# A change to a kernel

A Trainium2 kernel in raw Bass. Each change is traced through the code before it is run; then its result is given, and at the end why.

## The inputs

From the reference program:

~~~python
kernel_name = 'mk_prb_d1_jaxref_r8_842d31'
_drawn_inputs = setup_inputs
def setup_inputs(seed: int=0):
    np.random.seed(seed)
    _w = jnp.asarray
    def _L0_attn_setup():
        import jax, jax.numpy as jnp
        import numpy as np
        HIDDEN = 128
        NUM_HEADS = 16
        HEAD_DIM = 64
        NUM_KV_HEADS = 4
        def _xavier(key, out_dim, in_dim):
            limit = jnp.sqrt(6.0 / (in_dim + out_dim)).astype(jnp.float32)
            return jax.random.uniform(key, (out_dim, in_dim), jnp.float32, -limit, limit)
        key = jax.random.key(seed)
        kx, kq, kk, kv, ko = jax.random.split(key, 5)
        return {'hidden_states': jax.random.normal(kx, (2, 256, HIDDEN), jnp.float32), 'Wq': _xavier(kq, NUM_HEADS * HEAD_DIM, HIDDEN), 'Wk': _xavier(kk, NUM_KV_HEADS * HEAD_DIM, HIDDEN), 'Wv': _xavier(kv, NUM_KV_HEADS * HEAD_DIM, HIDDEN), 'Wo': _xavier(ko, HIDDEN, NUM_HEADS * HEAD_DIM)}
    _L0_attn_in = _L0_attn_setup()
    def _L0_ffn_setup():
        import jax, jax.numpy as jnp
        import numpy as np
        D, FF, E, K = (128, 128, 8, 2)
        B, S = (4, 128)
        def _gelu(x):
            return jax.nn.gelu(x, approximate=False)
        key = jax.random.key(seed)
        ks = jax.random.split(key, 12)
        s = 0.02
        return {'x': jax.random.normal(ks[0], (B, S, D), jnp.float32), 'gate_w': jax.random.normal(ks[1], (D, E), jnp.float32) * s, 'gate_b': jnp.zeros((E,), jnp.float32), 'sw1': jax.random.normal(ks[2], (D, FF), jnp.float32) * s, 'sb1': jnp.zeros((FF,), jnp.float32), 'sw2': jax.random.normal(ks[3], (FF, D), jnp.float32) * s, 'sb2': jnp.zeros((D,), jnp.float32), 'w1': jax.random.normal(ks[4], (E, D, FF), jnp.float32) * s, 'b1': jnp.zeros((E, FF), jnp.float32), 'w2': jax.random.normal(ks[5], (E, FF, D), jnp.float32) * s, 'b2': jnp.zeros((E, D), jnp.float32)}
    _L0_ffn_in = _L0_ffn_setup()
    _d = {'L0_attn_hidden_states': _L0_attn_in['hidden_states'], 'L0_attn_Wq': _L0_attn_in['Wq'], 'L0_attn_Wk': _L0_attn_in['Wk'], 'L0_attn_Wv': _L0_attn_in['Wv'], 'L0_attn_Wo': _L0_attn_in['Wo'], 'L0_ffn_gate_w': _L0_ffn_in['gate_w'], 'L0_ffn_gate_b': _L0_ffn_in['gate_b'], 'L0_ffn_sw1': _L0_ffn_in['sw1'], 'L0_ffn_sb1': _L0_ffn_in['sb1'], 'L0_ffn_sw2': _L0_ffn_in['sw2'], 'L0_ffn_sb2': _L0_ffn_in['sb2'], 'L0_ffn_w1': _L0_ffn_in['w1'], 'L0_ffn_b1': _L0_ffn_in['b1'], 'L0_ffn_w2': _L0_ffn_in['w2'], 'L0_ffn_b2': _L0_ffn_in['b2']}
    _x0 = _d['L0_attn_hidden_states']
    _d['L0_attn_hidden_states'] = jax.random.normal(jax.random.fold_in(jax.random.key(seed), 1), (1, 2048, 128), dtype=_x0.dtype)
    del _x0
    return _d
def setup_inputs(seed=0):
    import zlib
    import numpy as np
    out = dict(_drawn_inputs(seed))
    spreads = {'L0_ffn_gate_b': (0.0, 0.51),
     'L0_ffn_sb1': (0.0, 0.755),
     'L0_ffn_sb2': (0.0, 0.1),
     'L0_ffn_b1': (0.0, 0.8),
     'L0_ffn_b2': (0.0, 0.361)}
    factors = {'L0_ffn_gate_w': 2.872, 'L0_ffn_w1': 8.0, 'L0_ffn_w2': 8.0}
    for name, (base, spread) in spreads.items():
        noise = np.random.default_rng([zlib.crc32(name.encode()), seed]).standard_normal(out[name].shape)
        drawn = base * np.exp(spread * noise) if base else spread * noise
        out[name] = jnp.asarray(drawn.astype(out[name].dtype))
    for name, factor in factors.items():
        out[name] = (out[name] * factor).astype(out[name].dtype)
    return out
~~~

## The kernel

This version passes the check below.

~~~python
import concourse.bass as bass
from concourse import mybir
from contextlib import ExitStack
P = 128
S = 2048
D = 128
HD = 64
KV = 4
REP = 4
H = KV * REP
E = 8
NE = E + 1
NT = S // P
CH = 4
NC = NT // CH
W = CH * P
EPS = 1e-5
SCALE = HD ** -0.5
NEG = -1e30
NG = NT * KV
NQ = 4
NP = 10
NST = 3
LAG = 3
PAIR = 2
SUM = 3
LONG = 5
GROUPS = [(g // KV, g % KV) for g in range(NG)]
UNITS = [(g, i, qt - i) for g, (qt, kv) in enumerate(GROUPS) for i in range(qt + 1)]
FIRST = [next(u for u, x in enumerate(UNITS) if x[0] == g) for g in range(NG)]
COUNT = [qt + 1 for qt, _ in GROUPS]
LAST = [FIRST[g] + COUNT[g] - 1 for g in range(NG)]
NU = len(UNITS)
SLACK = [min([10] + [FIRST[n] + LAG - LAST[g] for n in (g + 2,) if n < NG]) for g in range(NG)]
TAIL = {5: (3, 4, 5, 5), 6: (3, 4, 5, 6), 7: (3, 5, 6, 7), 8: (4, 5, 7, 8), 9: (4, 6, 7, 9), 10: (4, 6, 8, 10)}
DEN, REC, DIV, PROJ = ([LAST[g] + TAIL[SLACK[g]][k] for g in range(NG)] for k in range(4))
END = PROJ[-1] + 1
def behind(u, lag):
    for v in (u, u - lag):
        if 0 <= v < NU and (v == u) == (COUNT[UNITS[v][0]] < LONG):
            return v
    return None
def max_chunks(g):
    left, at, out = COUNT[g] * P, 0, []
    while left:
        w = min(left, W)
        if left - w == P:
            w -= P
        out.append((at, w))
        at, left = at + w, left - w
    return out
def max_steps(g):
    return [("M", g, h, c) for h in range(REP) for c in range(len(max_chunks(g)))]
def steps_in(g):
    m = max_steps(g + 2) if g + 2 < NG else []
    r = [("R", g + 1, 0, 0)] if g + 1 < NG else []
    q = [("Q", g + 3, 0, 0)] if g + 3 < NG else []
    a, b = len(m) // 4, 3 * len(m) // 4
    return m[:a] + r + m[a:b] + q + m[b:]
def steps_of(u):
    g, i, _ = UNITS[u]
    s, n = steps_in(g), COUNT[g]
    return s[len(s) * i // n:len(s) * (i + 1) // n]
def later_q(u):
    out = []
    if u and COUNT[UNITS[u - 1][0]] >= LONG:
        out += [s for s in steps_of(u - 1) if s[0] == "Q"]
    if COUNT[UNITS[u][0]] < LONG:
        out += [s for s in steps_of(u) if s[0] == "Q"]
    return out
EARLY = {7: [("C", 0, 0, 0)], 8: [("C", 1, 0, 0)], 10: [("C", 2, 0, 0)], 12: [("C", 3, 0, 0)],
         18: [("Q", 0, 0, 0)], 20: [("Q", 1, 0, 0)], 22: [("Q", 2, 0, 0)],
         24: max_steps(0), 27: [("R", 0, 0, 0)], 28: max_steps(1)}
NF = NC * NE
STREAM = [s for n in range(NF) for s in EARLY.get(n, [])] + [s for u in range(NU) for s in steps_of(u)]
MORDER = {s: n for n, s in enumerate(x for x in STREAM if x[0] == "M")}
def role(u):
    g, i, _ = UNITS[u]
    n = COUNT[g]
    if i == 0:
        return "only" if n == 1 else "wait"
    if i == 1:
        return "second"
    if i % 3 == 2:
        return "single" if i == n - 1 else "left"
    return "right" if i % 3 == 0 else "single"
def count(roles):
    out, n = [], 0
    for u in range(NU):
        n += role(u) in roles
        out.append(n)
    return out
ADDS = count(("only", "second", "right", "single"))
PAIRS = count(("right",))
RIGHTS = [u for u in range(NU) if role(u) == "right"]
def layer(nc, x, wqT, wkT, wvT, woT, gw, gb, b1T, w1, sw1, w2, sw2, b2, sb2, out):
    f32, f32r = mybir.dt.float32, mybir.dt.float32r
    ALU, ACT, AX = mybir.AluOpType, mybir.ActivationFunctionType, mybir.AxisListType
    ctx = ExitStack()
    with ctx:
        def sb(name, shape, dt=f32):
            return ctx.enter_context(nc.sbuf_tensor(name, shape, dt))
        def sem(name):
            return ctx.enter_context(nc.semaphore(name))
        wq_sb = sb("wq_sb", [P, H * HD])
        wk_sb = sb("wk_sb", [P, KV * HD])
        wv_sb = sb("wv_sb", [P, KV * HD])
        wo_sb = sb("wo_sb", [P, H // 2, D])
        gw_sb = sb("gw_sb", [P, E])
        gb_sb = sb("gb_sb", [1, E])
        w1_sb = sb("w1_sb", [P, NE, D])
        w2_sb = sb("w2_sb", [P, NE, D])
        b1_sb = sb("b1_sb", [P, NE])
        b2_sb = sb("b2_sb", [NE, D])
        ident = sb("ident", [P, P])
        negident = sb("negident", [P, P])
        ones = sb("ones", [P, P])
        ones_r = sb("ones_r", [P, HD + 1], f32r)
        causal = sb("causal", [P, W])
        x_sb = sb("x_sb", [P, NT, D])
        xn = sb("xn", [P, NT, D])
        xnT = sb("xnT", [P, S])
        stats = sb("stats", [P, NT, 6])
        mv = sb("mv", [P, NT, 2])
        vare = sb("vare", [P, NT])
        std = sb("std", [P, NT])
        r0 = sb("r0", [P, NT])
        r1 = sb("r1", [P, NT])
        rstd = sb("rstd", [P, NT])
        k_hl = sb("k_hl", [P, KV, S], f32r)
        k_h1 = sb("k_h1", [HD + 1, KV, S], f32r)
        v_sb = sb("v_sb", [P, NT, KV * HD])
        lg = sb("lg", [P, NT, E])
        gmax = sb("gmax", [P, NT])
        gexp = sb("gexp", [P, NT, E])
        gsum = sb("gsum", [P, NT])
        grec = sb("grec", [P, NT])
        gp = sb("gp", [P, NT, 2 * E])
        top = sb("top", [P, NT, E])
        rest = sb("rest", [P, NT, 2 * E])
        comb = sb("comb", [P, NT, NE])
        combT = sb("combT", [NE, S])
        hT = sb("hT", [P, 3, W])
        yacc = xn
        q_hh = sb("q_hh", [P, NQ, W], f32r)
        q_lm = sb("q_lm", [HD + 1, NQ, W], f32r)
        part = sb("part", [P, 2, REP, 4])
        gmx = sb("gmx", [P, 2, REP])
        diag = sb("diag", [P, 2, W], f32r)
        junk = sb("junk", [P, W])
        pT = sb("pT", [P, NP, W])
        acc = sb("acc", [P, 2, W])
        pair = sb("pair", [P, 2, W])
        logd = sb("logd", [P, W // 2])
        guess = sb("guess", [P, 2, W // 2])
        dr = sb("dr", [P, W // 2])
        minus = sb("minus", [P, W // 2])
        on = sb("on", [P, 2, W // 2])
        bank = [ctx.enter_context(nc.psum_tensor(f"bank{n}", [P, W], f32)) for n in range(8)]
        PRE, ST, OD, MISC = bank[0:2], bank[2:5], bank[5:7], bank[7]
        HB, YB = bank[2:5], bank[5:7]
        x_in = [sem(f"x_in{c}") for c in range(NC)]
        wkv_in, gate_in, w1_in, w2_in, wq_in, wo_in = map(sem, ("wkv_in", "gate_in", "w1_in", "w2_in", "wq_in", "wo_in"))
        consts, kdup, masked, summed = map(
            sem, ("consts", "kdup", "masked", "summed"))
        ln_step, xn_ready, kl_ready, gate_step, comb_ready, y_added = map(
            sem, ("ln_step", "xn_ready", "kl_ready", "gate_step", "comb_ready", "y_added"))
        ql_ready, pre_used, max_ready, paired, newton, on_ready, att_added = map(
            sem, ("ql_ready", "pre_used", "max_ready", "paired", "newton", "on_ready", "att_added"))
        diag_ready = sem("diag_ready")
        std_ready, xnT_ready, kh_ready, v_ready, gexp_ready, h_ready = map(
            sem, ("std_ready", "xnT_ready", "kh_ready", "v_ready", "gexp_ready", "h_ready"))
        combT_ready, qh_ready, q_twice, row_ready, exp_ready, logd_ready, guess_ready = map(
            sem, ("combT_ready", "qh_ready", "q_twice", "row_ready", "exp_ready", "logd_ready", "guess_ready"))
        xT_done, k_done, v_done, lg_done, cT_done, h_done, y_done = map(
            sem, ("xT_done", "k_done", "v_done", "lg_done", "cT_done", "h_done", "y_done"))
        q_done, pre_done, row_done, st_done, pv_done, den_done, out_done = map(
            sem, ("q_done", "pre_done", "row_done", "st_done", "pv_done", "den_done", "out_done"))
        stored = sem("stored")
        def half(ap, r):
            return ap.rearrange("p (a r q) -> p r a q", a=2, r=2)[:, r]
        def pairs(ap):
            return ap.rearrange("p (a q) -> p a q", a=2)
        block = ctx.enter_context(nc.Block())
        @block.sync
        def _(sp):
            for c in range(NC):
                sp.dma_start(x_sb[:, CH * c:CH * c + CH, :],
                             x[W * c:W * c + W, :].rearrange("(t p) d -> p t d", p=P)).then_inc(x_in[c], 16)
            sp.dma_start(w1_sb[:, 0:E, :], w1.rearrange("e d f -> d e f")).then_inc(w1_in, 16)
            sp.dma_start(w1_sb[:, E, :], sw1).then_inc(w1_in, 16)
            sp.dma_start(b1_sb[:, :], b1T).then_inc(w1_in, 16)
            sp.dma_start(wo_sb[:, :, :], woT).then_inc(wo_in, 16)
            for t in range(NT):
                sp.wait_ge(att_added, KV * (t + 1))
                sp.dma_start(out[P * t:P * t + P, :], yacc[:, t, :]).then_inc(stored, 16)
            sp.wait_ge(stored, 16 * NT)
        @block.gpsimd
        def _(pool):
            pool.memset(ident[:, :], 0.0).then_inc(consts, 1)
            pool.memset(negident[:, :], 0.0).then_inc(consts, 1)
            pool.memset(ones[:, :], 1.0).then_inc(consts, 1)
            pool.memset(ones_r[:, :].bitcast(f32), 1.0).then_inc(consts, 1)
            pool.memset(causal[:, :], 0.0).then_inc(consts, 1)
            pool.memset(gp[:, :, :], -1.0).then_inc(consts, 1)
            pool.memset(comb[:, :, E:NE], 1.0).then_inc(consts, 1)
            pool.wait_ge(consts, 7)
            pool.memset(k_h1[HD:HD + 1, :, :].bitcast(f32), 1.0).then_inc(consts, 1)
            pool.wait_ge(consts, 8)
            pool.affine_select(out=ident[:, :], in_=ident[:, :], compare_op=ALU.not_equal, fill=1.0, base=0,
                               pattern=[[-1, P]], channel_multiplier=1).then_inc(consts, 1)
            pool.affine_select(out=negident[:, :], in_=negident[:, :], compare_op=ALU.not_equal, fill=-1.0, base=0,
                               pattern=[[-1, P]], channel_multiplier=1).then_inc(consts, 1)
            pool.affine_select(out=causal[:, W - P:W], in_=causal[:, W - P:W], compare_op=ALU.is_ge, fill=NEG, base=0,
                               pattern=[[-1, P]], channel_multiplier=1).then_inc(consts, 1)
            for n in range(2 * NC):
                c, p = n // 2, n % 2
                pool.wait_ge(kh_ready, 2 * n + 2)
                pool.tensor_copy(k_h1[0:HD, 2 * p:2 * p + 2, W * c:W * c + W],
                                 k_hl[0:HD, 2 * p:2 * p + 2, W * c:W * c + W]).then_inc(kdup, 1)
            def add(u):
                g, what = UNITS[u][0], role(u)
                here, total = pT[:, u % NP, :], acc[:, g % 2, :]
                if what == "right":
                    pool.wait_ge(paired, PAIRS[u])
                else:
                    pool.wait_ge(exp_ready, u + 1)
                if what in ("only", "second"):
                    pool.wait_ge(masked, g + 1)
                    if g >= 2:
                        pool.wait_ge(den_done, g - 1)
                if what == "only":
                    pool.tensor_copy(total, here).then_inc(summed, 1)
                elif what == "second":
                    pool.tensor_tensor(total, pT[:, (u - 1) % NP, :], here, ALU.add).then_inc(summed, 1)
                elif what in ("right", "single"):
                    pool.wait_ge(summed, ADDS[u - 1])
                    pool.tensor_tensor(total, total, pair[:, PAIRS[u] % 2, :] if what == "right" else here,
                                       ALU.add).then_inc(summed, 1)
            for u in range(NU + SUM):
                for v in (u - 1, u):
                    if 0 <= v < NU and UNITS[v][1] == 0 and (v == u) == (COUNT[UNITS[v][0]] < LONG):
                        pool.wait_ge(exp_ready, v + 1)
                        p = pT[:, v % NP, :].rearrange("p (h q) -> p h q", h=REP)
                        pool.affine_select(out=p, in_=p, compare_op=ALU.is_ge, fill=0.0, base=0,
                                           pattern=[[0, REP], [1, P]], channel_multiplier=-1).then_inc(masked, 1)
                v = behind(u, SUM)
                if v is not None:
                    add(v)
        @block.scalar
        def _(act):
            act.dma_start(wk_sb[:, :], wkT).then_inc(wkv_in, 16)
            act.dma_start(wv_sb[:, :], wvT).then_inc(wkv_in, 16)
            act.dma_start(gw_sb[:, :], gw).then_inc(gate_in, 16)
            act.dma_start(gb_sb[:, :], gb).then_inc(gate_in, 16)
            act.dma_start(w2_sb[:, 0:E, :], w2.rearrange("e f d -> f e d")).then_inc(w2_in, 16)
            act.dma_start(w2_sb[:, E, :], sw2).then_inc(w2_in, 16)
            act.dma_start(b2_sb[0:E, :], b2).then_inc(w2_in, 16)
            act.dma_start(b2_sb[E:NE, :], sb2).then_inc(w2_in, 16)
            act.dma_start(wq_sb[:, :], wqT).then_inc(wq_in, 16)
            act.wait_ge(ln_step, 3)
            nc.scalar.activation(std[:, :], vare[:, :], ACT.Sqrt).then_inc(std_ready, 1)
            for c in range(NC):
                act.wait_ge(xT_done, c + 1)
                nc.scalar.activation(xnT[:, W * c:W * c + W], bank[c % 2][:, :], ACT.Copy).then_inc(xnT_ready, 1)
                for p in range(2):
                    n = 2 * c + p
                    act.wait_ge(k_done, n + 1)
                    for r in range(2):
                        nc.scalar.activation(k_hl[0:HD, 2 * p + r, W * c:W * c + W],
                                             bank[2 + p][HD * r:HD * r + HD, :], ACT.Copy).then_inc(kh_ready, 1)
                for m in range(2):
                    n = 2 * c + m
                    act.wait_ge(v_done, n + 1)
                    nc.scalar.activation(v_sb[:, 2 * n:2 * n + 2, :],
                                         bank[4 + m][:, :].rearrange("p (t d) -> p t d", t=2),
                                         ACT.Copy).then_inc(v_ready, 1)
            act.wait_ge(gate_step, 2)
            nc.scalar.activation(gexp[:, :, :], lg[:, :, :], ACT.Exp).then_inc(gexp_ready, 1)
            def prepare(step):
                kind, g, h, c = step
                if kind == "C":
                    act.wait_ge(cT_done, g + 1)
                    nc.scalar.activation(combT[:, W * g:W * g + W], MISC[0:NE, :], ACT.Copy).then_inc(combT_ready, 1)
                if kind == "Q":
                    act.wait_ge(q_done, g + 1)
                    if g >= NQ:
                        act.wait_ge(st_done, LAST[g - NQ] + 1)
                    for r in range(2):
                        nc.scalar.activation(half(q_hh[0:HD, g % NQ, :], r),
                                             pairs(MISC[HD * r:HD * r + HD, 0:2 * P]), ACT.Copy).then_inc(qh_ready, 1)
                    act.wait_ge(qh_ready, 2 * (g + 1))
                    nc.scalar.activation(q_hh[HD:P, g % NQ, :], q_hh[0:HD, g % NQ, :].bitcast(f32),
                                         ACT.Copy).then_inc(q_twice, 1)
                if kind == "R":
                    act.wait_ge(row_done, g + 1)
                    if g >= NQ:
                        act.wait_ge(st_done, LAST[g - NQ] + 1)
                    nc.scalar.activation(q_lm[HD:HD + 1, g % NQ, :], MISC[HD:HD + 1, :], ACT.Copy).then_inc(row_ready, 1)
            def build_diag(g):
                act.wait_ge(max_ready, g + 1)
                if g >= 2:
                    act.wait_ge(row_done, g - 1)
                for h in range(REP):
                    last = nc.scalar.activation(diag[:, g % 2, P * h:P * h + P], negident[:, :], ACT.Copy,
                                                scale=gmx[:, g % 2, h:h + 1])
                last.then_inc(diag_ready, 1)
            act.wait_ge(w1_in, 48)
            for n in range(NF):
                act.wait_ge(h_done, n + 1)
                if n >= 3:
                    act.wait_ge(y_done, n - 2)
                nc.scalar.activation(hT[:, n % 3, :], HB[n % 3][:, :], ACT.Gelu,
                                     bias=b1_sb[:, n % NE:n % NE + 1]).then_inc(h_ready, 1)
                for s in EARLY.get(n, []):
                    prepare(s)
                    if s[0] == "M" and s in (max_steps(0)[-1], max_steps(1)[-1]):
                        build_diag(s[1])
            nc.scalar.preload_act_table_set("natural_log_exp_and_others")
            for u in range(END):
                for g in range(NG):
                    if REC[g] == u:
                        act.wait_ge(den_done, g + 1)
                        if g:
                            act.wait_ge(guess_ready, g)
                        nc.scalar.activation(logd[:, :], OD[g % 2][:, W // 2:W], ACT.Ln).then_inc(logd_ready, 1)
                        act.wait_ge(logd_ready, g + 1)
                        if g >= 2:
                            act.wait_ge(newton, 2 * (g - 1))
                        nc.scalar.activation(guess[:, g % 2, :], logd[:, :], ACT.Exp, scale=-1.0).then_inc(guess_ready, 1)
                if u >= NU:
                    continue
                act.wait_ge(st_done, u + 1)
                if u >= NP:
                    act.wait_ge(pv_done, u - NP + 1)
                    v = u - NP
                    what = role(v)
                    if what in ("left", "right"):
                        act.wait_ge(paired, PAIRS[v + 1] if what == "left" else PAIRS[v])
                    else:
                        act.wait_ge(summed, ADDS[v + 1] if what == "wait" else ADDS[v])
                nc.scalar.activation(pT[:, u % NP, :], ST[u % NST][:, :], ACT.Exp, scale=SCALE).then_inc(exp_ready, 1)
                g, i, _ = UNITS[u]
                if 1 <= g < NG - 1 and i == (COUNT[g] >= LONG):
                    build_diag(g + 1)
                for s in steps_of(u):
                    prepare(s)
        @block.vector
        def _(dve):
            for c in range(NC):
                dve.wait_ge(x_in[c], 16)
                for t in range(CH * c, CH * c + CH):
                    last = nc.vector.bn_stats(stats[:, t, :], x_sb[:, t, :])
            last.then_inc(ln_step, 1)
            dve.wait_ge(ln_step, 1)
            for t in range(NT):
                last = nc.vector.bn_aggr(mv[:, t, :], stats[:, t, :])
            last.then_inc(ln_step, 1)
            dve.wait_ge(ln_step, 2)
            nc.vector.tensor_scalar(vare[:, :], mv[:, :, 1], EPS, None, ALU.add).then_inc(ln_step, 1)
            dve.wait_ge(ln_step, 3)
            dve.wait_ge(std_ready, 1)
            nc.vector.reciprocal(r0[:, :], std[:, :]).then_inc(ln_step, 1)
            dve.wait_ge(ln_step, 4)
            nc.vector.tensor_tensor(r1[:, :], r0[:, :], r0[:, :], ALU.mult).then_inc(ln_step, 1)
            dve.wait_ge(ln_step, 5)
            nc.vector.tensor_tensor(rstd[:, :], r1[:, :], vare[:, :], ALU.mult).then_inc(ln_step, 1)
            dve.wait_ge(ln_step, 6)
            nc.vector.tensor_scalar(r1[:, :], rstd[:, :], -0.5, 1.5, ALU.mult, ALU.add).then_inc(ln_step, 1)
            dve.wait_ge(ln_step, 7)
            nc.vector.tensor_tensor(rstd[:, :], r0[:, :], r1[:, :], ALU.mult).then_inc(ln_step, 1)
            dve.wait_ge(ln_step, 8)
            for c in range(NC):
                for t in range(CH * c, CH * c + CH):
                    last = nc.vector.tensor_scalar(xn[:, t, :], x_sb[:, t, :], mv[:, t, 0:1], rstd[:, t:t + 1],
                                                   ALU.subtract, ALU.mult)
                last.then_inc(xn_ready, 1)
            for n in range(2 * NC):
                c, p = n // 2, n % 2
                dve.wait_ge(kh_ready, 2 * n + 2)
                for r in range(2):
                    k = 2 * p + r
                    last = nc.vector.tensor_tensor(k_hl[HD:P, k, W * c:W * c + W], bank[2 + p][HD * r:HD * r + HD, :],
                                                   k_hl[0:HD, k, W * c:W * c + W].bitcast(f32), ALU.subtract)
                last.then_inc(kl_ready, 1)
            dve.wait_ge(lg_done, 1)
            logits = bank[6][:, 0:NT * E].rearrange("p (t e) -> p t e", t=NT)
            nc.vector.reduce_max(gmax[:, :], logits, AX.X).then_inc(gate_step, 1)
            dve.wait_ge(gate_step, 1)
            nc.vector.tensor_tensor(lg[:, :, :], logits, gmax[:, :, None].broadcast_to([P, NT, E]),
                                    ALU.subtract).then_inc(gate_step, 1)
            dve.wait_ge(gexp_ready, 1)
            nc.vector.reduce_sum(gsum[:, :], gexp[:, :, :], AX.X).then_inc(gate_step, 1)
            dve.wait_ge(gate_step, 3)
            nc.vector.reciprocal(grec[:, :], gsum[:, :]).then_inc(gate_step, 1)
            dve.wait_ge(gate_step, 4)
            dve.wait_ge(consts, 8)
            nc.vector.tensor_tensor(gp[:, :, 0:E], gexp[:, :, :], grec[:, :, None].broadcast_to([P, NT, E]),
                                    ALU.mult).then_inc(gate_step, 1)
            dve.wait_ge(gate_step, 5)
            for t in range(NT):
                last = nc.vector.max(top[:, t, :], gp[:, t, 0:E])
            last.then_inc(gate_step, 1)
            dve.wait_ge(gate_step, 6)
            nc.vector.memset(top[:, :, 2:E], -1.0).then_inc(gate_step, 1)
            dve.wait_ge(gate_step, 7)
            for t in range(NT):
                last = nc.vector.match_replace(rest[:, t, :], top[:, t, :], gp[:, t, :], 0.0)
            last.then_inc(gate_step, 1)
            dve.wait_ge(gate_step, 8)
            nc.vector.tensor_tensor(comb[:, :, 0:E], gp[:, :, 0:E], rest[:, :, 0:E], ALU.subtract).then_inc(comb_ready, 1)
            dve.wait_ge(comb_ready, 1)
            def prepare_q(step):
                kind, g, h, c = step
                if kind == "Q":
                    dve.wait_ge(qh_ready, 2 * (g + 1))
                    if g >= NQ:
                        dve.wait_ge(st_done, LAST[g - NQ] + 1)
                    for r in range(2):
                        nc.vector.tensor_tensor(half(q_lm[0:HD, g % NQ, :], r),
                                                pairs(MISC[HD * r:HD * r + HD, 0:2 * P]),
                                                half(q_hh[0:HD, g % NQ, :].bitcast(f32), r),
                                                ALU.subtract).then_inc(ql_ready, 1)
            def prepare(step):
                kind, g, h, c = step
                if kind == "M":
                    n, chunks = MORDER[step], max_chunks(g)
                    at, w = chunks[c]
                    dve.wait_ge(pre_done, n + 1)
                    if h == 0 and c == 0 and g >= 2:
                        dve.wait_ge(max_ready, g - 1)
                    src, dst = PRE[n % 2][:, 0:w], part[:, g % 2, h, c:c + 1]
                    if c < len(chunks) - 1:
                        nc.vector.reduce_max(dst, src, AX.X).then_inc(pre_used, 1)
                    else:
                        dve.wait_ge(pre_used, n)
                        nc.vector.tensor_tensor_reduce(out=junk[:, 0:w], in0=src, in1=causal[:, W - w:W], scale=1.0,
                                                       scalar=NEG, op0=ALU.add, op1=ALU.max,
                                                       accum_out=dst).then_inc(pre_used, 1)
                    if h == REP - 1 and c == len(chunks) - 1:
                        dve.wait_ge(pre_used, n + 1)
                        if g >= 2:
                            dve.wait_ge(diag_ready, g - 1)
                        nc.vector.reduce_max(gmx[:, g % 2, :], part[:, g % 2, :, 0:len(chunks)],
                                             AX.X).then_inc(max_ready, 1)
            dve.wait_ge(consts, 11)
            for n in range(NF + 1):
                if n:
                    m = n - 1
                    c, e = m // NE, m % NE
                    dve.wait_ge(y_done, m + 1)
                    if m:
                        dve.wait_ge(y_added, m)
                    for t in range(CH):
                        tile = CH * c + t
                        last = nc.vector.scalar_tensor_tensor(
                            out=yacc[:, tile, :], in0=YB[m % 2][:, P * t:P * t + P], scalar=comb[:, tile, e:e + 1],
                            in1=x_sb[:, tile, :] if e == 0 else yacc[:, tile, :], op0=ALU.mult, op1=ALU.add)
                    last.then_inc(y_added, 1)
                for s in EARLY.get(n, []):
                    prepare_q(s)
                    prepare(s)
            dve.wait_ge(y_added, NF)
            for u in range(END):
                v = behind(u, PAIR)
                if v is not None and role(v) == "right":
                    dve.wait_ge(exp_ready, v + 1)
                    if PAIRS[v] > 2:
                        dve.wait_ge(summed, ADDS[RIGHTS[PAIRS[v] - 3]])
                    nc.vector.tensor_tensor(pair[:, PAIRS[v] % 2, :], pT[:, (v - 1) % NP, :], pT[:, v % NP, :],
                                            ALU.add).then_inc(paired, 1)
                for g in range(NG):
                    if DIV[g] == u:
                        dve.wait_ge(guess_ready, g + 1)
                        r = guess[:, g % 2, :]
                        nc.vector.tensor_tensor(dr[:, :], OD[g % 2][:, W // 2:W], r, ALU.mult).then_inc(newton, 1)
                        dve.wait_ge(newton, 2 * g + 1)
                        nc.vector.scalar_tensor_tensor(out=minus[:, :], in0=dr[:, :], scalar=2.0, in1=r,
                                                       op0=ALU.subtract, op1=ALU.mult).then_inc(newton, 1)
                        dve.wait_ge(newton, 2 * g + 2)
                        if g >= 2:
                            dve.wait_ge(out_done, g - 1)
                        nc.vector.scalar_tensor_tensor(out=on[:, g % 2, :], in0=OD[g % 2][:, 0:W // 2], scalar=-1.0,
                                                       in1=minus[:, :], op0=ALU.mult, op1=ALU.mult).then_inc(on_ready, 1)
                for g in range(NG):
                    if PROJ[g] == u:
                        qt = GROUPS[g][0]
                        dve.wait_ge(out_done, g + 1)
                        if g:
                            dve.wait_ge(att_added, g)
                        nc.vector.tensor_tensor(yacc[:, qt, :], OD[g % 2][:, 0:D], yacc[:, qt, :],
                                                ALU.add).then_inc(att_added, 1)
                if u < NU:
                    for s in steps_of(u):
                        prepare(s)
                    for s in later_q(u):
                        prepare_q(s)
        @block.tensor
        def _(pe):
            mm = nc.tensor.matmul
            pe.wait_ge(consts, 11)
            def transpose_x(c):
                pe.wait_ge(xn_ready, c + 1)
                if c >= 2:
                    pe.wait_ge(xnT_ready, c - 1)
                for t in range(CH):
                    last = nc.tensor.transpose(bank[c % 2][:, P * t:P * t + P], xn[:, CH * c + t, :], ident[:, :])
                last.then_inc(xT_done, 1)
            transpose_x(0)
            pe.wait_ge(wkv_in, 32)
            pe.wait_ge(gate_in, 32)
            for c in range(NC):
                if c + 1 < NC:
                    transpose_x(c + 1)
                pe.wait_ge(xnT_ready, c + 1)
                cols = xnT[:, W * c:W * c + W]
                for p in range(2):
                    if c:
                        pe.wait_ge(kl_ready, 2 * (c - 1) + p + 1)
                    mm(bank[2 + p][:, :], wk_sb[:, P * p:P * p + P], cols, start=True, stop=True).then_inc(k_done, 1)
                for m in range(2):
                    if c:
                        pe.wait_ge(v_ready, 2 * (c - 1) + m + 1)
                    for t in range(2):
                        tile = CH * c + 2 * m + t
                        last = mm(bank[4 + m][:, t * KV * HD:(t + 1) * KV * HD], xnT[:, P * tile:P * tile + P],
                                  wv_sb[:, :], start=True, stop=True)
                    last.then_inc(v_done, 1)
                for tile in range(CH * c, CH * c + CH):
                    dst = bank[6][:, E * tile:E * tile + E]
                    mm(dst, xnT[:, P * tile:P * tile + P], gw_sb[:, :], start=True, stop=False)
                    last = mm(dst, ones[0:1, :], gb_sb[:, :], start=False, stop=True)
            last.then_inc(lg_done, 1)
            def prepare(step):
                kind, g, h, c = step
                if kind == "C":
                    if g == 0:
                        pe.wait_ge(comb_ready, 1)
                    else:
                        pe.wait_ge(combT_ready, g)
                    for t in range(CH):
                        last = nc.tensor.transpose(MISC[0:NE, P * t:P * t + P], comb[:, CH * g + t, :], ident[:, :])
                    last.then_inc(cT_done, 1)
                if kind == "Q":
                    qt, kv = GROUPS[g]
                    pe.wait_ge(combT_ready, NC)
                    if g:
                        pe.wait_ge(ql_ready, 2 * g)
                    if g >= 3:
                        pe.wait_ge(row_ready, g - 1)
                    if g == 0:
                        pe.wait_ge(wq_in, 16)
                    for a in range(2):
                        pair = 2 * kv + a
                        last = mm(MISC[:, P * a:P * a + P], wq_sb[:, P * pair:P * pair + P],
                                  xnT[:, P * qt:P * qt + P], start=True, stop=True)
                    last.then_inc(q_done, 1)
                if kind == "M":
                    n = MORDER[step]
                    at, w = max_chunks(g)[c]
                    if h == 0 and c == 0:
                        pe.wait_ge(qh_ready, 2 * (g + 1))
                        pe.wait_ge(kdup, 2 * NC)
                    if n >= 2:
                        pe.wait_ge(pre_used, n - 1)
                    mm(PRE[n % 2][:, 0:w], q_hh[0:HD, g % NQ, P * h:P * h + P],
                       k_h1[0:HD, GROUPS[g][1], at:at + w], start=True, stop=True).then_inc(pre_done, 1)
                if kind == "R":
                    pe.wait_ge(diag_ready, g + 1)
                    pe.wait_ge(ql_ready, 2 * min(max(g + 2, 3), NG))
                    mm(MISC[0:HD + 1, :], ones_r[:, :], diag[:, g % 2, :], start=True, stop=True).then_inc(row_done, 1)
            pe.wait_ge(kl_ready, 2 * NC)
            pe.wait_ge(v_ready, 2 * NC)
            pe.wait_ge(gate_step, 2)
            pe.wait_ge(w1_in, 48)
            pe.wait_ge(w2_in, 64)
            for n in range(NF + 1):
                if n < NF:
                    c, e = n // NE, n % NE
                    if n >= 3:
                        pe.wait_ge(h_ready, n - 2)
                    mm(HB[n % 3][:, :], w1_sb[:, e, :], xnT[:, W * c:W * c + W], start=True,
                       stop=True).then_inc(h_done, 1)
                if n:
                    m = n - 1
                    c, e = m // NE, m % NE
                    pe.wait_ge(h_ready, m + 1)
                    if m >= 2:
                        pe.wait_ge(y_added, m - 1)
                    if e == E:
                        pe.wait_ge(combT_ready, c + 1)
                    for t in range(CH):
                        dst = YB[m % 2][:, P * t:P * t + P]
                        last = mm(dst, hT[:, m % 3, P * t:P * t + P], w2_sb[:, e, :], start=True, stop=e < E)
                        if e == E:
                            last = mm(dst, combT[:, P * (CH * c + t):P * (CH * c + t) + P], b2_sb[:, :], start=False,
                                      stop=True)
                    last.then_inc(y_done, 1)
                for s in EARLY.get(n, []):
                    prepare(s)
            pe.wait_ge(h_ready, NF)
            pe.wait_ge(y_added, NF)
            pe.wait_ge(wo_in, 16)
            for u in range(END):
                if u < NU:
                    g, i, j = UNITS[u]
                    kv = GROUPS[g][1]
                    if i == 0:
                        pe.wait_ge(q_twice, g + 1)
                        pe.wait_ge(ql_ready, 2 * (g + 1))
                        pe.wait_ge(row_ready, g + 1)
                    if u >= NST:
                        pe.wait_ge(exp_ready, u - NST + 1)
                    dst, keys = ST[u % NST][:, :], slice(P * j, P * j + P)
                    mm(dst, k_hl[:, kv, keys], q_hh[:, g % NQ, :], start=True, stop=False)
                    mm(dst, k_h1[:, kv, keys], q_lm[:, g % NQ, :], start=False, stop=True).then_inc(st_done, 1)
                for g in range(NG):
                    if PROJ[g] == u:
                        pe.wait_ge(on_ready, g + 1)
                        for a in range(2):
                            last = mm(OD[g % 2][:, 0:D], on[:, g % 2, P * a:P * a + P],
                                      wo_sb[:, 2 * GROUPS[g][1] + a, :], start=a == 0, stop=a == 1)
                        last.then_inc(out_done, 1)
                if 0 <= u - LAG < NU:
                    v = u - LAG
                    g, i, j = UNITS[v]
                    kv = GROUPS[g][1]
                    if i == 0:
                        pe.wait_ge(masked, g + 1)
                        if g >= 2:
                            pe.wait_ge(att_added, g - 1)
                    pe.wait_ge(exp_ready, v + 1)
                    for r in range(2):
                        last = mm(OD[g % 2][HD * r:HD * r + HD, 0:W // 2], v_sb[:, j, HD * kv:HD * kv + HD],
                                  pT[:, v % NP, W // 2 * r:W // 2 * (r + 1)], start=i == 0, stop=i == COUNT[g] - 1)
                    last.then_inc(pv_done, 1)
                for g in range(NG):
                    if DEN[g] == u:
                        pe.wait_ge(summed, ADDS[LAST[g]])
                        for r in range(2):
                            last = mm(OD[g % 2][HD * r:HD * r + HD, W // 2:W], ones[:, 0:HD],
                                      acc[:, g % 2, W // 2 * r:W // 2 * (r + 1)], start=True, stop=True)
                        last.then_inc(den_done, 1)
                if u < NU:
                    for s in steps_of(u):
                        prepare(s)
def kernel(L0_attn_hidden_states, L0_attn_Wq, L0_attn_Wk, L0_attn_Wv, L0_attn_Wo, L0_ffn_gate_w, L0_ffn_gate_b,
           L0_ffn_sw1, L0_ffn_sb1, L0_ffn_sw2, L0_ffn_sb2, L0_ffn_w1, L0_ffn_b1, L0_ffn_w2, L0_ffn_b2):
    import numpy as np
    import concourse.bacc as bacc
    from concourse import mybir as mb
    from concourse.bass_utils import run_bass_kernel_spmd
    def a(v):
        return np.asarray(v)
    wo = a(L0_attn_Wo).T.reshape(KV, 2, 2, HD, D).transpose(1, 3, 0, 2, 4).reshape(P, H // 2, D)
    laid = {
        "x": a(L0_attn_hidden_states).reshape(S, D), "wqT": a(L0_attn_Wq).T, "wkT": a(L0_attn_Wk).T,
        "wvT": a(L0_attn_Wv).T, "woT": wo, "gw": a(L0_ffn_gate_w), "gb": a(L0_ffn_gate_b).reshape(1, E),
        "b1T": np.concatenate([a(L0_ffn_b1), a(L0_ffn_sb1)[None]]).T, "w1": a(L0_ffn_w1), "sw1": a(L0_ffn_sw1),
        "w2": a(L0_ffn_w2), "sw2": a(L0_ffn_sw2), "b2": a(L0_ffn_b2), "sb2": a(L0_ffn_sb2).reshape(1, D),
    }
    nc = bacc.Bacc("TRN2", target_bir_lowering=False, num_devices=1)
    arrays, args = {}, []
    for name, v in laid.items():
        v = np.ascontiguousarray(v)
        arrays[f"in_{name}"] = v
        args.append(nc.dram_tensor(f"in_{name}", v.shape, mb.dt.from_np(v.dtype), kind="ExternalInput").ap())
    out = nc.dram_tensor("out", (S, D), mb.dt.float32, kind="ExternalOutput").ap()
    layer(nc, *args, out)
    r = run_bass_kernel_spmd(nc, [arrays], core_ids=[0])
    return r.results[0]["out"].reshape(1, S, D)
~~~

## The check

Each version is built for the chip and then run in the instruction-level simulator with its race detector on. The run must end, and the outputs must be finite and agree with the reference within bounds. A version can fail by a data race, a semaphore race, a deadlock, NaN or inf, wrong values, a read of memory that it has not written, or a refusal by the build. The simulator fills memory that was never written with NaN and refuses most reads of bytes that still belong to an earlier tile. The race detector takes semaphore waits and drains, with what follows from them, as order. Queue order serves between TensorE's matmuls and transposes, except in the row-tile case below; on another engine it does not order a compute instruction's write after an earlier compute instruction's read, whatever the distance. It also counts as data races, when nothing orders them, two engines on one PSUM bank and 32-partition quadrant, reads included; two matmuls from different row tiles of one tiling mode into one bank and quadrant; and two Pool instructions in which different Q7 cores both read or both write the same 16 partitions, the cores being counted from each operand's start partition. A wait on an engine's compute instruction covers its earlier compute instructions. Most reads of SBUF or PSUM bytes last written under another tensor's name are refused, padding included.

## Change 1, to the kernel above

~~~diff
--- before.py
+++ after.py
@@ -22,10 +22,11 @@
 NP = 10
 NST = 3
 LAG = 3
-PAIR = 2
-SUM = 3
-LONG = 5
-GROUPS = [(g // KV, g % KV) for g in range(NG)]
+PAIR = 1
+SUM = 2
+SHORT = 16
+ASCENDING = [(g // KV, g % KV) for g in range(NG)]
+GROUPS = [x for pair in zip(ASCENDING[SHORT:2 * SHORT], ASCENDING[:SHORT]) for x in pair] + ASCENDING[2 * SHORT:]
 UNITS = [(g, i, qt - i) for g, (qt, kv) in enumerate(GROUPS) for i in range(qt + 1)]
 FIRST = [next(u for u, x in enumerate(UNITS) if x[0] == g) for g in range(NG)]
 COUNT = [qt + 1 for qt, _ in GROUPS]
@@ -35,11 +36,7 @@
 TAIL = {5: (3, 4, 5, 5), 6: (3, 4, 5, 6), 7: (3, 5, 6, 7), 8: (4, 5, 7, 8), 9: (4, 6, 7, 9), 10: (4, 6, 8, 10)}
 DEN, REC, DIV, PROJ = ([LAST[g] + TAIL[SLACK[g]][k] for g in range(NG)] for k in range(4))
 END = PROJ[-1] + 1
-def behind(u, lag):
-    for v in (u, u - lag):
-        if 0 <= v < NU and (v == u) == (COUNT[UNITS[v][0]] < LONG):
-            return v
-    return None
+assert all(x == sorted(x) for x in (DEN, REC, DIV, PROJ))
 def max_chunks(g):
     left, at, out = COUNT[g] * P, 0, []
     while left:
@@ -61,16 +58,9 @@
     g, i, _ = UNITS[u]
     s, n = steps_in(g), COUNT[g]
     return s[len(s) * i // n:len(s) * (i + 1) // n]
-def later_q(u):
-    out = []
-    if u and COUNT[UNITS[u - 1][0]] >= LONG:
-        out += [s for s in steps_of(u - 1) if s[0] == "Q"]
-    if COUNT[UNITS[u][0]] < LONG:
-        out += [s for s in steps_of(u) if s[0] == "Q"]
-    return out
 EARLY = {7: [("C", 0, 0, 0)], 8: [("C", 1, 0, 0)], 10: [("C", 2, 0, 0)], 12: [("C", 3, 0, 0)],
          18: [("Q", 0, 0, 0)], 20: [("Q", 1, 0, 0)], 22: [("Q", 2, 0, 0)],
-         24: max_steps(0), 27: [("R", 0, 0, 0)], 28: max_steps(1)}
+         23: max_steps(0), 27: [("R", 0, 0, 0)], 28: max_steps(1)}
 NF = NC * NE
 STREAM = [s for n in range(NF) for s in EARLY.get(n, [])] + [s for u in range(NU) for s in steps_of(u)]
 MORDER = {s: n for n, s in enumerate(x for x in STREAM if x[0] == "M")}
@@ -191,8 +181,8 @@
             sp.dma_start(w1_sb[:, E, :], sw1).then_inc(w1_in, 16)
             sp.dma_start(b1_sb[:, :], b1T).then_inc(w1_in, 16)
             sp.dma_start(wo_sb[:, :, :], woT).then_inc(wo_in, 16)
-            for t in range(NT):
-                sp.wait_ge(att_added, KV * (t + 1))
+            for t in sorted(range(NT), key=lambda t: GROUPS.index((t, KV - 1))):
+                sp.wait_ge(att_added, GROUPS.index((t, KV - 1)) + 1)
                 sp.dma_start(out[P * t:P * t + P, :], yacc[:, t, :]).then_inc(stored, 16)
             sp.wait_ge(stored, 16 * NT)
         @block.gpsimd
@@ -238,15 +228,14 @@
                     pool.tensor_tensor(total, total, pair[:, PAIRS[u] % 2, :] if what == "right" else here,
                                        ALU.add).then_inc(summed, 1)
             for u in range(NU + SUM):
-                for v in (u - 1, u):
-                    if 0 <= v < NU and UNITS[v][1] == 0 and (v == u) == (COUNT[UNITS[v][0]] < LONG):
-                        pool.wait_ge(exp_ready, v + 1)
-                        p = pT[:, v % NP, :].rearrange("p (h q) -> p h q", h=REP)
-                        pool.affine_select(out=p, in_=p, compare_op=ALU.is_ge, fill=0.0, base=0,
-                                           pattern=[[0, REP], [1, P]], channel_multiplier=-1).then_inc(masked, 1)
-                v = behind(u, SUM)
-                if v is not None:
-                    add(v)
+                v = u - 1
+                if 0 <= v < NU and UNITS[v][1] == 0:
+                    pool.wait_ge(exp_ready, v + 1)
+                    p = pT[:, v % NP, :].rearrange("p (h q) -> p h q", h=REP)
+                    pool.affine_select(out=p, in_=p, compare_op=ALU.is_ge, fill=0.0, base=0,
+                                       pattern=[[0, REP], [1, P]], channel_multiplier=-1).then_inc(masked, 1)
+                if 0 <= u - SUM < NU:
+                    add(u - SUM)
         @block.scalar
         def _(act):
             act.dma_start(wk_sb[:, :], wkT).then_inc(wkv_in, 16)
@@ -341,7 +330,7 @@
                         act.wait_ge(summed, ADDS[v + 1] if what == "wait" else ADDS[v])
                 nc.scalar.activation(pT[:, u % NP, :], ST[u % NST][:, :], ACT.Exp, scale=SCALE).then_inc(exp_ready, 1)
                 g, i, _ = UNITS[u]
-                if 1 <= g < NG - 1 and i == (COUNT[g] >= LONG):
+                if 1 <= g < NG - 1 and i == min(1, COUNT[g] - 1):
                     build_diag(g + 1)
                 for s in steps_of(u):
                     prepare(s)
@@ -462,8 +451,8 @@
                     prepare(s)
             dve.wait_ge(y_added, NF)
             for u in range(END):
-                v = behind(u, PAIR)
-                if v is not None and role(v) == "right":
+                v = u - PAIR
+                if 0 <= v < NU and role(v) == "right":
                     dve.wait_ge(exp_ready, v + 1)
                     if PAIRS[v] > 2:
                         dve.wait_ge(summed, ADDS[RIGHTS[PAIRS[v] - 3]])
@@ -490,11 +479,11 @@
                             dve.wait_ge(att_added, g)
                         nc.vector.tensor_tensor(yacc[:, qt, :], OD[g % 2][:, 0:D], yacc[:, qt, :],
                                                 ALU.add).then_inc(att_added, 1)
+                for s in steps_of(u - 1) if 0 < u <= NU else []:
+                    prepare_q(s)
                 if u < NU:
                     for s in steps_of(u):
                         prepare(s)
-                    for s in later_q(u):
-                        prepare_q(s)
         @block.tensor
         def _(pe):
             mm = nc.tensor.matmul
~~~

### Trace

1. The diff, in order.
- Constants: `PAIR` 2→1, `SUM` 3→2, `LONG` removed, `SHORT = 16` added. `GROUPS` now interleaves old groups 16..31 with 0..15, which alters `UNITS`, `FIRST`, `COUNT`, `LAST`, `SLACK` and `DEN`/`REC`/`DIV`/`PROJ`.
- `behind` is removed and an assert on sorted tails is added.
- `later_q` is removed, and `EARLY` moves `max_steps(0)` from 24 to 23 (banks `PRE`, `pre_done`, `pre_used`).
- Sync: order of the `out` stores and their `att_added` thresholds.
- Pool: the mask always runs one unit behind and the add two units behind (`masked`, `summed`, `pT`, `acc`).
- Scalar: `build_diag(g + 1)` is now called at `i == min(1, COUNT[g] - 1)` (`diag`, `diag_ready`).
- Vector: pair sums run one unit behind; `prepare_q` of unit u-1 runs in iteration u, before the M steps (`ql_ready`, `MISC`).

2. New counts. g=0 is (4,0) with 5 units, g=1 is (0,0) with 1, and so on: 5,1 for g 0..7, then 6,2 for g 8..15, 7,3 for 16..23, 8,4 for 24..31, and 9 from g=32. FIRST: 0, 5, 6, 11, 12, 17, 18, 23, 24, 30, 32.

3. Does the table lookup or the assert refuse the build? SLACK[g] = min(10, 4 + COUNT[g+1]). Even g gives 5, 6, 7, 8; odd g gives 9 or 10, all keys of `TAIL`. g=0: LAST 4, tails 7, 8, 9, 9. g=1: LAST 5, tails 9, 11, 12, 14. g=2: LAST 10, tails 13, 14, 15, 15. g=7: LAST 23, PROJ 33; g=8: LAST 29, PROJ 35. g=31 takes +10, and g=32 ends 9 units later and also takes +10. All four lists stay sorted, so the assert holds.

4. EARLY at n=23. `max_steps(0)` has COUNT 5, so 640 keys: 512 would leave 128, hence chunks (0,384) and (384,256), 8 steps. PE issues them after `y_done` reaches 23. DVE reaches its n=23 steps on exactly that value. Q0 ran at n=18, so `qh_ready` 2 is available. ACT then builds diag 0 on `max_ready` 1, and R0 at n=27 finds `diag_ready` 1. M1 at n=28 has 4 steps, then diag 1 is built. This part closes.

5. Stores. For t=4, `GROUPS.index((4,3))` is 6, so the wait is `att_added` ≥ 7; the four additions to tile 4 are g=0,2,4,6. For t=0 the index is 7 and the wait 8. The additions are chained by `dve.wait_ge(att_added, g)`, so count k means the first k groups. The sort makes the waits ascend. Each tile is complete when stored.

6. Pool lags. Mask of v runs in iteration v+1; PE wants `masked` at v+3. Add of v runs at v+2, while DEN is at LAST+3 or later. For g=2, "second" is unit 7, added at iteration 9, and its wait for `den_done` 1 is met by DEN[0]=7. For g=3 the add of unit 11 runs at 13, DEN[1]=9. Pair sums run at v+1, ahead of the add at v+2. No cycle here.

7. Q reads on Vector. Q(3) is issued in group 0, and its residual is written at the next Vector iteration, before that iteration's M steps. R(2) in group 1 has PE waiting on `ql_ready` ≥ 8, which is Q3's pair. Vector reaches it without needing anything PE issues after R(2). The final trip u=NU is covered by `0 < u <= NU`. MISC stays ordered: Q(g) waits `row_ready` g-1, R waits `ql_ready`.

8. When is the diagonal matrix built, relative to its R step? `steps_in(g)` puts R(g+1) after `m[:a]`, with a = len(m)//4. PE does `pe.wait_ge(diag_ready, g + 1)` in R. ACT builds diag(g+1) after the exp of unit i = min(1, COUNT[g]-1) and before that unit's `prepare` calls. So R must not fall in unit i=0 of any group with two or more units.
- g=1 (1 unit): build at i=0, before `prepare`; R(2) also there. Closes.
- g=2 (5 units): M(4) has 8 steps, s has 10, a=2, R at index 2. Unit 0 takes s[0:2], unit 1 takes s[2:4]. The build at i=1 precedes it. Closes.
- g=8 (6 units): M(10) covers 768 keys, two chunks, 8 steps; R at index 2. Unit 0 takes s[0:1], unit 1 takes s[1:3]. Closes.
- g=9 (2 units, (1,0)): M(11) has COUNT 2, 256 keys, one chunk, 4 steps. s = M, R(10), M, M, Q(12), M: 6 entries, a=1, R at index 1. Unit 0 takes s[0:3] = M, R(10), M. Here R falls in unit 0, while `min(1, COUNT[9] - 1)` is 1, so the build waits for unit 1.

9. Following g=9 at u=30 = FIRST[9]. `diag_ready` so far: diags 0 and 1 from EARLY, and diag g+1 from g=1..8, so diags 0..9 and value 10. PE at u=30 issues the score matmuls, the first M, then in R(10) waits `diag_ready` ≥ 11. ACT at u=30 does the exp; the condition asks i == 1 and i is 0, so nothing is built. It goes into `prepare(("R", 10, 0, 0))` and waits `act.wait_ge(row_done, 11)`. That increment is attached to the very matmul PE has not issued. `diag_ready` is raised only by ACT after this wait.

10. Could anything else raise either semaphore? `diag_ready` is incremented only at `last.then_inc(diag_ready, 1)` in `build_diag`, on ACT; `row_done` only in PE's R step. Even without ACT's wait, unit 31's exp needs `st_done` ≥ 32, which PE issues after R(10). The cycle is closed twice over. The old test `i == (COUNT[g] >= LONG)` gave i=0 for 2-unit groups, so this cycle comes from the changed line.

11. Remaining places: groups of 3 units have s of 6 with unit 0 taking s[0:2], again holding R, so they would meet the same cycle. Races before u=30: `gmx` for M(10) is guarded by `diag_ready` ≥ 9, `part` by `max_ready`, `acc` by `den_done`, `on` by `out_done`. None was found open.

12. Weighing: no build refusal follows, and no earlier race was found in the first thirty units. The circular wait between TensorE's `diag_ready` ≥ 11 and ScalarE's `row_done` ≥ 11 at u=30 rests on fixed program order and occurs on every schedule. The expected failure is a deadlock at the start of group 9.

Verdict before the run: it deadlocks (chance of passing: 3 in 100).

### Result

The version deadlocked.

~~~text
DeadlockException: Deadlock detected!
simulate(): machine quiescent with 6 timeline(s) still parked — deadlock:
  Core 0: ACT waits for PE, PE waits for ACT.
  Core 0: ACT is stuck at I-2032 (EventSemaphore, just before kernel.py:288): row_done (Sem150) is 10 and must be >= 11. PE I-9616 (Matmult, kernel.py:560) would add 1, but comes 1 instruction after I-9615, where PE is stuck; 53 more instructions would add to it.
  Core 0: PE is stuck at I-9615 (EventSemaphore, just before kernel.py:560): diag_ready (Sem127) is 10 and must be >= 11. ACT I-2043 (Activation, kernel.py:294) would add 1, but comes 8 instructions after I-2032, where ACT is stuck; 53 more instructions would add to it.
  Core 0: PL is stuck at I-229 (TensorScalarAffineSelect, kernel.py:235): exp_ready (Sem138) is 31 and must be >= 33. ACT I-2037 (Activation, kernel.py:331) would add 1, but comes 3 instructions after I-2032, where ACT is stuck; 512 more instructions would add to it.
  Core 0: DVE is stuck at I-5926 (EventSemaphore, just before kernel.py:426): pre_done (Sem149) is 69 and must be >= 70. PE I-9618 (Matmult, kernel.py:555) would add 1, but comes 2 instructions after I-9615, where PE is stuck; 570 more instructions would add to it.
  Core 0: SP is stuck at I-63 (DMACopy, kernel.py:186): att_added (Sem126) is 7 and must be >= 8. DVE I-5953 (TensorTensor, kernel.py:480) would add 1, but comes 21 instructions after I-5926, where DVE is stuck; 56 more instructions would add to it.
~~~

## Trying a fix

Steps 8 and 9 found this fault: ACT at `row_done` 10 of 11 and PE at `diag_ready` 10 of 11 are R(10) in unit 30, with `build_diag(10)` deferred to unit 31. Groups 11, 13, 15 and the three-unit groups share it.

~~~diff
--- before.py
+++ after.py
@@ -331,5 +331,5 @@
                 nc.scalar.activation(pT[:, u % NP, :], ST[u % NST][:, :], ACT.Exp, scale=SCALE).then_inc(exp_ready, 1)
                 g, i, _ = UNITS[u]
-                if 1 <= g < NG - 1 and i == min(1, COUNT[g] - 1):
+                if 1 <= g < NG - 1 and i == (("R", g + 1, 0, 0) not in steps_of(FIRST[g])):
                     build_diag(g + 1)
                 for s in steps_of(u):
~~~

The build moves to unit 0 exactly where R(g+1) lies there, and stays at unit 1 elsewhere; R never precedes it. In unit 0 it needs `max_ready` g+2, whose M steps end in group g-1, and `row_done` g, also earlier, so no new cycle follows. Groups 10 to 63 were never reached, so a later fault may have been hidden; recounting tails, `MISC` and slot guards shows none, which leaves a small risk. Chance of passing: 91 in 100.

The patched version passed the check.

The run confirms that placing the build by where R lies removes the cycle and that the check finds no second fault behind it; the patched version was not run on a chip. The patch cures the fault and adds no semaphore wait. It keeps the new group order and lags, and gives up only the later build in groups of two and three units. The code shows no other place to mend.

## Why change 1 failed

The rule comes from the code: an engine cannot pass its own wait, so a cycle closes where each of two increments lies behind the other engine's wait. The original test built the diagonal in unit 0 for every group below `LONG`, and in longer groups R came no earlier than unit 1.

A chip would hang too: the Trainium skill's page on debugging hangs names an unsatisfiable set of semaphore waits as a cause.

The trace in hindsight. The verdict before the run was right, and by the right cause. Steps 8 and 9 decided it, and both hold.

The recount of `pre_done` agrees: 69 is 12 early M steps, 56 in groups 0 to 8 and one in group 9. The message also bears out step 5's threshold of 8 for tile 0, with `att_added` at 7.

Step 11's three-unit groups do hold R in unit 0, but the failing run never reached them. The patched version asks `steps_of(FIRST[g])` where R lies, so it has neither form of the cycle.

To carry over. When work groups are reordered or an `i ==` test for a producer step is rewritten, compute for each group which unit holds the consuming step, since its place depends on the group's own size and on the number of steps spread over it. Then check that the engine that issues the producer does so before each of its own waits for the consumer or for work queued behind the consumer.
